# A change to a kernel

A Trainium2 kernel in raw Bass. Each change is traced through the code before it is run; then its result is given, and at the end why.

## The inputs

The reference program's inputs, by name, type and shape:

~~~text
x: float32 [2, 2048, 512]
ctx_2048: float32 [2, 154, 1024]
L0_attn_Wqkv: float32 [512, 1536]
L0_attn_bqkv: float32 [1536]
L0_attn_Wproj: float32 [512, 512]
L0_attn_bproj: float32 [512]
L0_attn_mapping: int32 [2048]
L0_xattn_Wq: float32 [512, 1024]
L0_xattn_Wkv: float32 [1024, 2048]
L0_xattn_null_kv: float32 [2, 64]
L0_xattn_Wout: float32 [1024, 512]
L0_xattn_ln_scale: float32 [512]
L0_xattn_ln_bias: float32 [512]
L0_ffn_Wr: float32 [512, 8]
L0_ffn_br: float32 [8]
L0_ffn_W1: float32 [8, 512, 512]
L0_ffn_b1: float32 [8, 512]
L0_ffn_W2: float32 [8, 512, 512]
L0_ffn_b2: float32 [8, 512]
~~~

## The kernel

This version passes the check below. Parts that the changes do not touch are left out, as marked.

~~~python
import concourse.bass as bass
from concourse import mybir
from concourse.alu_op_type import AluOpType as ALU
from contextlib import ExitStack
F32 = mybir.dt.float32
F32R = mybir.dt.float32r
I32 = mybir.dt.int32
ACT = mybir.ActivationFunctionType
AX = mybir.AxisListType
P = 128
B, M, D = 2, 2048, 512
T = B * M
NT = T // P
G = 4
NG = NT // G
KD = D // P
H1, D1, SEG, DIL, BLK = 16, 32, 128, 4, 64
NSEG = M // SEG
NKEY = SEG // DIL
# ... lines 20 to 26 left out
PW = 160
INNER = H2 * D2
KI = INNER // P
# ... lines 30 to 35 left out
def need(eng, sem, value):
    if not isinstance(value, int) or value > 0:
        eng.wait_ge(sem, value)
def hold(eng, sem, value):
    if not isinstance(value, int) or value > 0:
        eng.wait_ge(sem, value)
        eng.nop(nofuse=True)
# ... lines 43 to 47 left out
def decoder_kernel(nc, x, ctx, wqkv, bqkv, wproj, bproj, mapping, wq2, wkv2, null_kv, wout, ln_scale, ln_bias,
                   wr, br, w1, b1, w2, b2, out):
    x_rows = x.rearrange("b t d -> (b t) d")
    x_tiles = x_rows.rearrange("(n p) d -> p n d", p=P)
    out_rows = out.rearrange("b t d -> (b t) d")
    out_tiles = out_rows.rearrange("(n p) d -> p n d", p=P)
    x1_dram = nc.dram_tensor("x1_scratch", (T, D), F32, kind="Internal").ap()
    x1_tiles = x1_dram.rearrange("(n p) d -> p n d", p=P)
    slots_dram = nc.dram_tensor("slot_rows", (2 * T, ROW), F32, kind="Internal").ap()
    slot_tiles = slots_dram.rearrange("(n p) d -> p n d", p=P)
    with ExitStack() as keep:
        def sb(name, shape, dt=F32, stack=keep):
            return stack.enter_context(nc.sbuf_tensor(name, shape, dt))
        taken = []
        def sem(name):
            taken.append(nc.alloc_semaphore(name=name))
            return taken[-1]
        def release_sems():
# ... lines 66 to 72 stand in the diff
        head_mask = sb("head_mask", [P, 4])
        minus_half = sb("minus_half", [P, 4])
        rev = sb("rev", [P, E])
        token_int = sb("token_int", [P, NT], I32)
        token_f = sb("token_f", [P, NT])
# ... lines 78 to 85 left out
        stage_a = ExitStack()
        with stage_a:
            wq_h = sb("wq_h", [P, KD, D], F32R, stage_a)
            wq_l = sb("wq_l", [P, KD, D], F32R, stage_a)
            wp_h = sb("wp_h", [P, KD, D], F32R, stage_a)
            wp_l = sb("wp_l", [P, KD, D], F32R, stage_a)
            bproj_b = sb("bproj_b", [P, D], F32, stage_a)
            bq_col = sb("bq_col", [P, KD], F32, stage_a)
            k1 = sb("k1", [P, KD, B * NSEG, NKEY], F32, stage_a)
# ... lines 95 to 101 stand in the diff
                      null_kv, ln_scale, ln_bias, wr, br, slot_tiles, ident, upper, ones, head_mask, minus_half, rev,
                      token_int, token_f, bproj_b, lns_b, lnb_b, br_b, wr_sb, k2, v2_main, v2_rest,
# ... lines 104 to 110 stand in the diff
        with ExitStack() as st:
            cross_attention(nc, sem, lambda *a: sb(*a, stack=st), bank, x1_tiles, out_tiles, slots_dram, wq2, wout,
                            ident, upper, ones, minus_half, rev, token_int, token_f, lns_b, lnb_b, br_b, wr_sb, k2,
                            v2_main, v2_rest)
        keys_values.close()
        release_sems()
        with ExitStack() as st:
            experts(nc, sem, lambda *a: sb(*a, stack=st), bank, slot_tiles, out_rows, w1, b1, w2, b2, ident,
                    minus_half)
def setup(nc, sem, sb, bank, x_rows, ctx, wqkv, bqkv, wproj, bproj, mapping, wkv2, null_kv, ln_scale, ln_bias, wr, br,
          slot_tiles, ident, upper, ones, head_mask, minus_half, rev, token_int, token_f, bproj_b, lns_b, lnb_b, br_b,
          wr_sb, k2, v2_main, v2_rest, wq_h, wq_l, wp_h, wp_l, bq_col, k1, v1, idx_all, head_pick, head_spread,
# ... lines 123 to 136 left out
    v_tmp = sb("v_tmp", [P, 2, D])
    v_last = v_tmp[:, :, :].rearrange("p a d -> p (a d)")
# ... lines 139 to 150 left out
    maps_loaded, biases_loaded = sem("maps_loaded"), sem("biases_loaded")
    ctx_loaded = [sem("ctx_loaded0"), sem("ctx_loaded1"), sem("ctx_loaded_rest")]
    raw_loaded = [sem("raw_loaded0"), sem("raw_loaded1")]
    raw_high, raw_low = sem("raw_high"), sem("raw_low")
    keys_zeroed, spread_made = sem("keys_zeroed"), sem("spread_made")
    zeroed, masks, tables = sem("zeroed"), sem("masks"), sem("tables")
    ctx_zeroed, null_k_loaded, null_v_loaded = sem("ctx_zeroed"), sem("null_k_loaded"), sem("null_v_loaded")
    prefilled, empty_made, rest_placed = sem("prefilled"), sem("empty_made"), sem("rest_placed")
    turned, turned_high, turned_low = sem("turned"), sem("turned_high"), sem("turned_low")
    kv_done, block_done, kv_evac = sem("kv_done"), sem("block_done"), sem("kv_evac")
    xk_loaded, xk_stats, xk_aggr, xk_eps = sem("xk_loaded"), sem("xk_stats"), sem("xk_aggr"), sem("xk_eps")
    xk_rstd, xk_norm, v_done, v_biased = sem("xk_rstd"), sem("xk_norm"), sem("v_done"), sem("v_biased")
    v_copied, v_copied_act = sem("v_copied"), sem("v_copied_act")
# ... lines 164 to 174 left out
    CR = 3 * 2
# ... lines 176 to 178 left out
    with block as block:
        @block.sync
        def _(sp):
            def load(u):
                src, chunks, _, _ = units[u]
                need(sp, raw_low, u - 1)
                sp.dma_start(raw[:, u % 2, :].rearrange("p (k n) -> p k n", k=chunks),
                             src.rearrange("(k p) n -> p k n", p=P)).then_inc(raw_loaded[u % 2], 16)
# ... lines 187 to 192 left out
            with nc.allow_non_contiguous_dma(reason="small tables by column"):
                sp.dma_start(kmap[:, :], mapping.rearrange("(n p f) -> p n f", p=P, f=DIL)[:, :, 0])\
                    .then_inc(maps_loaded, 16)
                for b in range(B):
                    sp.dma_start(map_raw[:, b * 16:(b + 1) * 16],
                                 mapping.rearrange("(n p) -> p n", p=P)).then_inc(maps_loaded, 16)
                    sp.dma_start(seg_raw[0:1, b * 32:(b + 1) * 32],
                                 mapping.rearrange("(a n f) -> a n f", a=1, f=BLK)[:, :, 0]).then_inc(maps_loaded, 16)
            load(1)
            with nc.allow_non_contiguous_dma(reason="small biases by column"):
# ... lines 203 to 205 left out
                sp.dma_start(bproj_b[:, :], bproj.partition_broadcast(P)).then_inc(biases_loaded, 16)
# ... lines 207 to 229 left out
            sp.dma_start(slot_tiles[:, 0:NT, :],
                         empty_row[:, :].rearrange("p (a d) -> p a d", a=1).to_broadcast([P, NT, ROW]))\
# ... lines 232 to 235 left out
        def _(pool):
            pool.memset(ctx_sb[:, 2, :], 0.0).then_inc(ctx_zeroed, 1)
            pool.memset(ident[:, :], 0.0).then_inc(masks, 1)
            pool.memset(upper[:, :], 1.0).then_inc(masks, 1)
            pool.memset(head_mask[:, :], 1.0).then_inc(masks, 1)
            pool.memset(ones[:, :], 1.0).then_inc(masks, 1)
            pool.memset(minus_half[:, :], -0.5).then_inc(masks, 1)
            pool.wait_ge(masks, 5)
            pool.affine_select(out=ident[:, :], in_=ident[:, :], compare_op=ALU.not_equal, fill=1.0, base=0,
                               pattern=[[-1, P]], channel_multiplier=1).then_inc(masks, 1)
            pool.affine_select(out=upper[:, :], in_=upper[:, :], compare_op=ALU.is_ge, fill=0.0, base=0,
                               pattern=[[1, P]], channel_multiplier=-1).then_inc(masks, 1)
            pool.affine_select(out=head_mask[:, :], in_=head_mask[:, :], compare_op=ALU.is_ge, fill=0.0, base=0,
                               pattern=[[-32, 4]], channel_multiplier=1).then_inc(masks, 1)
            pool.wait_ge(masks, 8)
            pool.affine_select(out=head_mask[:, :], in_=head_mask[:, :], compare_op=ALU.is_ge, fill=0.0, base=31,
                               pattern=[[32, 4]], channel_multiplier=-1).then_inc(masks, 1)
            pool.iota(token_int[:, :], pattern=[[P, NT]], base=0, channel_multiplier=1).then_inc(masks, 1)
            pool.memset(v_tmp[:, 0, :], 0.0).then_inc(masks, 1)
# ... lines 255 to 261 stand in the diff
                pool.wait_ge(turned, CR + 4 * b)
                for n in range(4):
                    pool.indirect_dma_start(out=xk[:, n, :], out_offset=None, in_=x_rows,
                                            in_offset=bass.IndirectOffsetOnAxis(ap=kidx[:, b, n:n + 1], axis=0))\
                        .then_inc(xk_loaded, 16)
                pool.wait_ge(xk_eps, b + 1)
                pool.tensor_tensor(rstd[:, :], var_eps[:, :], minus_half[:, :], ALU.pow).then_inc(xk_rstd, 1)
        @block.scalar
        def _(act):
            def split(u):
# ... lines 272 to 274 left out
                act.activation(units[u][2], raw[:, u % 2, :].rearrange("p (k n) -> p k n", k=units[u][1]), ACT.Copy)\
                    .then_inc(raw_high, 1)
            def turn(r):
                act.wait_ge(turned, r + 1)
                if r < CR:
                    dst = ct_h[:, 4 * (r % 2):4 * (r % 2) + 4, (r // 2) * P:(r // 2 + 1) * P]
                else:
                    dst = xkt[(r - CR) // 4][0][:, :, ((r - CR) % 4) * P:((r - CR) % 4 + 1) * P]
                act.activation(dst, bank[r % 2][:, :].rearrange("p (k t) -> p k t", k=4), ACT.Copy)\
# ... lines 284 to 290 left out
            for n in range(NC):
                split(n + 1)
                for c in range(HB if n < KB else 3):
                    act.wait_ge(kv_done, m + 1)
                    src = bank[2 + m % 3]
# ... lines 296 to 306 left out
                    elif c < 2:
                        last = act.activation(v2_main[:, c, (n - KB) * CB:(n - KB + 1) * CB], src[:, 0:CB], ACT.Copy)
                    else:
                        act.wait_ge(spread_made, 1)
                        last = act.activation(v_last[0:64, (n - KB) * CB:(n - KB + 1) * CB], src[0:64, 0:CB], ACT.Copy)
# ... lines 312 to 317 left out
            for s in range(2):
                rows = slice(s * D2, (s + 1) * D2)
                act.activation(k2[rows, :, :, s, LC:L2],
                               null_k[rows, 0:1].rearrange("p (a b c) -> p a b c", a=1, b=1)
                               .to_broadcast([D2, B, KI, 1]), ACT.Copy, scale=SCALE2)
            split(NC + 1)
            act.wait_ge(biases_loaded, 16 * 8)
            for b in range(B):
                for c in range(KD):
                    act.wait_ge(kv_done, m + 1)
                    act.activation(k1[:, c, b * NSEG:b * NSEG + NSEG, :],
                                   bank[2 + m % 3][:, :].rearrange("p (s k) -> p s k", s=NSEG), ACT.Identity,
                                   bias=bk_col[:, c:c + 1]).then_inc(kv_evac, 1)
                    m += 1
                    if b == 0:
                        turn(CR + 4 + c)
                for n in range(4):
# ... lines 335 to 345 stand in the diff
                    split(NC + 3)
            act.wait_ge(null_v_loaded, 16 * 4 * B)
        @block.vector
        def _(dve):
# ... lines 350 to 353 left out
            def split(u):
                dve.wait_ge(raw_high, u + 1)
                dve.tensor_tensor(units[u][3], raw[:, u % 2, :].rearrange("p (k n) -> p k n", k=units[u][1]),
                                  units[u][2].bitcast(F32), ALU.subtract)\
                    .then_inc(raw_low, 1)
            def turn(r):
                dve.wait_ge(turned_high, r + 1)
                if r < CR:
                    cols = (slice(None), slice(4 * (r % 2), 4 * (r % 2) + 4), slice((r // 2) * P, (r // 2 + 1) * P))
                    high, low = ct_h[cols], ct_l[cols]
                else:
                    cols = (slice(None), slice(None), slice(((r - CR) % 4) * P, ((r - CR) % 4 + 1) * P))
                    high, low = (a[cols] for a in xkt[(r - CR) // 4])
                dve.tensor_tensor(low, bank[r % 2][:, :].rearrange("p (k t) -> p k t", k=4), high.bitcast(F32),
                                  ALU.subtract).then_inc(turned_low, 1)
            def norm(b):
# ... lines 370 to 380 left out
                for n in range(4):
                    dve.tensor_scalar(xk[:, n, :], xk[:, n, :], mv[:, n, 0:1], rstd[:, n:n + 1], ALU.subtract,
                                      ALU.mult).then_inc(xk_norm, 1)
# ... lines 384 to 402 left out
            dve.wait_ge(masks, 10)
            dve.tensor_copy(token_f[:, :], token_int[:, :])
            dve.tensor_copy(head_pick[:, :].rearrange("p (h d) -> p h d", h=4),
                            head_mask[:, :].rearrange("p (h d) -> p h d", d=1).to_broadcast([P, 4, 8]))
            dve.wait_ge(masks, 12)
            dve.tensor_copy(head_spread[:, :, :].rearrange("p c m -> p (c m)"), v_tmp[:, 0, :])\
# ... lines 409 to 422 left out
            for b in range(B):
                for n in range(4):
                    i = 4 * b + n
                    dve.wait_ge(v_done, i + 1)
                    need(dve, v_copied, i - 1)
                    need(dve, v_copied_act, i - 1)
                    dve.tensor_tensor(v_tmp[:, i % 2, :], bank[5 + i % 2][:, :], bv_b[:, :], ALU.add)\
# ... lines 430 to 440 stand in the diff
                    split(NC + 3)
        @block.tensor
        def _(pe):
            pe.wait_ge(masks, 9)
            def turn(r, src):
                need(pe, turned_low, r - 1)
                for k in range(4):
                    last = pe.transpose(bank[r % 2][:, k * P:(k + 1) * P], src(k), ident[:, :])
# ... lines 449 to 457 left out
            for n in range(NC):
                pe.wait_ge(raw_low, n + 1)
                for c in range(HB if n < KB else 3):
                    need(pe, kv_evac, m - 2)
                    for k in range(KC):
                        if n < KB:
                            w = [a[:, n % 2, k, c * P:(c + 1) * P] for a in (wc_h, wc_l)]
                            last = product(pe, bank[2 + m % 3][:, 0:CTX_COLS], w,
# ... lines 466 to 477 left out
            for b in range(B):
# ... lines 479 to 481 left out
                for c in range(KD):
                    need(pe, kv_evac, m - 2)
                    for k in range(KD):
                        w = [a[:, k, c * P:(c + 1) * P] for a in wkv_a[0]]
                        last = product(pe, bank[2 + m % 3][:, :], w, [a[:, k, :] for a in (xkt_h, xkt_l)], k == 0,
# ... lines 487 to 492 left out
                for n in range(4):
                    i = 4 * b + n
                    need(pe, v_biased, i - 1)
                    for k in range(KD):
                        t = [a[:, k, n * P:(n + 1) * P] for a in (xkt_h, xkt_l)]
# ... lines 498 to 516 stand in the diff
    at_l = sb("a_at_l", [P, 2, KD, P], F32R)
    xr = sb("a_xr", [P, G, D])
    stats = sb("a_stats", [P, G, 6])
    mv = sb("a_mv", [P, G, 2])
    var_eps = sb("a_var_eps", [P, G])
# ... lines 522 to 534 stand in the diff
        with eng.Fori(1, NG - 2) as i:
            step(i)
        for i in (NG - 2, NG - 1, NG):
            step(i)
    def there(i):
        return not isinstance(i, int) or 0 <= i < NG
    def tiled(n):
        return not isinstance(n, int) or 0 <= n < NT
# ... lines 543 to 545 left out
    with block as block:
        @block.sync
        def _(sp):
            def step(i):
                for t in range(G):
                    n = G * i + t
                    k = (t + 2) % G
                    if tiled(n - 2):
                        need(sp, s["x1_made"], n - 1)
                        sp.dma_start(x1_tiles[:, n - 2, :], xr[:, k, :]).then_inc(x1_stored[k], 16)
                    if tiled(n + 2):
                        need(sp, x1_stored[k], 16 * (i if t < 2 else i + 1))
                        sp.dma_start(xr[:, k, :], x_tiles[:, n + 2, :]).then_inc(xr_loaded[k], 16)
            step(-2)
            run(sp, step)
            for t in range(G):
# ... lines 562 to 586 stand in the diff
                    n = G * i + t
                    m, k = n + 7, (t + 3) % G
                    early = isinstance(n, int) and n < 0
                    if tiled(n + 1) and not early:
                        values(n + 1, t + 1)
                    if tiled(n + 2) and not early:
                        keys(n + 2, t)
                    if tiled(n):
                        hold(pool, xr_loaded[t], 16 * (i + 1))
                        pool.tensor_tensor(xr[:, t, :], xr[:, t, :], bproj_b[:, :], ALU.add)\
                            .then_inc(s["res_biased"], 1)
                    if there(i + 2):
                        hold(pool, s["x_turned"], G * (i + 1) + t + 1)
# ... lines 600 to 602 left out
            def gather(m, k):
                hold(pool, s["slot_tables"], m + 1)
                pool.indirect_dma_start(out=xg[:, k, :], out_offset=None, in_=x_rows,
                                        in_offset=bass.IndirectOffsetOnAxis(ap=idx[:, k:k + 1], axis=0))\
                    .then_inc(s[f"gathered{k}"], 16)
            def power(m, k):
                hold(pool, s["eps_done"], m + 1)
                pool.tensor_tensor(rstd[:, k:k + 1], var_eps[:, k:k + 1], minus_half[:, 0:1], ALU.pow)\
# ... lines 611 to 613 left out
            keys(0, 0)
            keys(1, 1)
            values(0, 0)
# ... lines 617 to 620 left out
        def _(act):
            def expo(n, t):
                need(act, s["s_shifted"], n + 1)
                act.activation(prob[:, t % G, :], prob[:, t % G, :], ACT.Exp, scale=SCALE1).then_inc(s["s_exp"], 1)
            def q_copy(i, c):
                need(act, s["q_done"], KD * i + c + 1)
                act.activation(qt[:, c, :], q_bank[c % 2][:, :], ACT.Identity, bias=bq_col[:, c:c + 1])\
# ... lines 628 to 643 stand in the diff
                        if t == 1:
                            xt_copy(i + 1, 2)
                        elif t > 1:
                            q_copy(i + 1, 2 * (t - 2))
                    if tiled(n):
                        need(act, s["recip_spread"], n + 1)
                        act.activation(recip_t[:, :], r_bank[:, :], ACT.Copy).then_inc(s["recip_evac"], 1)
                        need(act, s["a_norm"], n + 1)
                        act.activation(at_h[:, t % 2, :, :], mixed[:, :].rearrange("p (c t) -> p c t", c=KD),
                                       ACT.Copy).then_inc(s["a_high"], 1)
# ... lines 654 to 662 left out
        def _(dve):
            def table(m, k):
                dve.tensor_scalar(idx[:, k:k + 1], idx_all[:, bass.ds(m, 1)], 0, None, ALU.add)\
                    .then_inc(s["slot_tables"], 1)
            def row_stats(m, k, group):
                need(dve, s[f"gathered{k}"], 16 * (group + 1))
                dve.bn_stats(stats[:, k, :], xg[:, k, :]).then_inc(s["stats_done"], 1)
                hold(dve, s["stats_done"], m + 1)
                dve.bn_aggr(mv[:, k, :], stats[:, k, :]).then_inc(s["aggr_done"], 1)
                need(dve, s["aggr_done"], m + 1)
                dve.tensor_scalar(var_eps[:, k:k + 1], mv[:, k, 1:2], EPS1, None, ALU.add).then_inc(s["eps_done"], 1)
            def norm(m, k):
                need(dve, s["rstd_done"], m + 1)
# ... lines 676 to 691 stand in the diff
                for t in range(G):
                    n = G * i + t
                    m, k = n + 7, (t + 3) % G
                    if there(i + 2):
                        need(dve, s[f"gathered{t}"], 16 * (i + 2))
                        table(n + 8, t)
                    if tiled(n - 2):
                        need(dve, s["proj_done"], n - 1)
                        need(dve, s["res_biased"], n - 1)
                        r = (t + 2) % G
                        dve.tensor_tensor(xr[:, r, :], o_bank[:, :], xr[:, r, :], ALU.add).then_inc(s["x1_made"], 1)
                    if t == 0 and there(i + 1):
                        xt_copy(i + 1, 0)
                    if tiled(n):
                        need(dve, s["sum_done"], n + 1)
                        dve.tensor_scalar(total[:, :], sum_bank[:, 0:P], EPS_SUM, None, ALU.add)\
# ... lines 708 to 716 stand in the diff
                        xt_copy(i + 1, 2)
# ... lines 718 to 724 stand in the diff
                        need(dve, s["a_high"], n + 1)
                        dve.tensor_tensor(at_l[:, t % 2, :, :], mixed[:, :].rearrange("p (c t) -> p c t", c=KD),
                                          at_h[:, t % 2, :, :].bitcast(F32), ALU.subtract).then_inc(s["a_low"], 1)
                    if t < 2 and there(i + 1):
                        xt_copy(i + 1, 2 * t + 1)
# ... lines 730 to 737 left out
            for k in range(G):
                norm(k, k)
            run(dve, step)
        @block.tensor
# ... lines 742 to 785 stand in the diff
                need(pe, s["q_evac"], KD * i + c - 1)
                for k in range(KD):
                    last = product(pe, q_bank[c % 2][:, :], [a[:, k, c * P:(c + 1) * P] for a in (wq_h, wq_l)],
                                   [a[:, k, :] for a in (xt_h, xt_l)], k == 0, k == KD - 1)
                last.then_inc(s["q_done"], 1)
            def project(n, t, first, end):
                if first == 0:
                    need(pe, s["a_low"], n + 1)
                    need(pe, s["x1_made"], n)
                for c in range(first, end):
                    last = product(pe, o_bank[:, :], [a[:, t % 2, c, :] for a in (at_h, at_l)],
                                   [a[:, c, :] for a in (wp_h, wp_l)], c == 0, c == KD - 1)
                if end == KD:
                    last.then_inc(s["proj_done"], 1)
            def step(i):
                for t in range(G):
                    n = G * i + t
                    if t == 0 and there(i + 1):
                        turn_x(i + 1, 0)
# ... lines 805 to 833 stand in the diff
    wq_h, wq_l = sb("b_wq_h", [P, KD, INNER], F32R), sb("b_wq_l", [P, KD, INNER], F32R)
    wo_h, wo_l = sb("b_wo_h", [P, KI, D], F32R), sb("b_wo_l", [P, KI, D], F32R)
    xn = sb("b_xn", [P, G, D])
    xt_h, xt_l = sb("b_xt_h", [P, KD, G * P], F32R), sb("b_xt_l", [P, KD, G * P], F32R)
    qt = sb("b_qt", [P, KI, G * P])
    prob = sb("b_prob", [P, 2, 4, PW, 4])
    raw = prob[:, :, :, :, :].rearrange("p a g k h -> p (a g k h)")[:, 0:2 * 2048].rearrange("p (a n) -> p a n", a=2)
# ... lines 841 to 847 left out
    neg_top, total, recip = sb("b_neg_top", [P, 2, H2]), sb("b_total", [P, 2, H2]), sb("b_recip", [P, 2, H2])
# ... lines 849 to 856 left out
    before = sb("b_before", [P, G + 1, E])
# ... lines 858 to 864 left out
    s = {n: sem("b_" + n) for n in names}
    raw_loaded = [sem("b_raw_loaded0"), sem("b_raw_loaded1")]
    x2_stored = [sem("b_x2_stored0"), sem("b_x2_stored1")]
    ln = {k: {n: sem(f"b_{k}_{n}") for n in ("stats", "aggr", "eps", "rstd")} for k in kinds}
    pt_bank, s_bank, q_bank, o_bank, w_bank, x_bank = bank[0:2], bank[2:4], bank[4], bank[5], bank[6], bank[7]
# ... lines 870 to 891 left out
    def tiled(n):
        return not isinstance(n, int) or 0 <= n < NT
# ... lines 894 to 896 left out
    with block as block:
        @block.sync
        def _(sp):
            def load_weights():
                for u, (src, _, _) in enumerate(units):
                    need(sp, s["raw_low"], u - 1)
                    sp.dma_start(raw[:, u % 2, :].rearrange("p (k n) -> p k n", k=4),
                                 src.rearrange("(k p) n -> p k n", p=P)).then_inc(raw_loaded[u % 2], 16)
            def step(i, *_):
                if isinstance(i, int) and i == -1:
                    load_weights()
                for t in range(G):
# ... lines 909 to 918 left out
                    if there(i + 2):
                        need(sp, s["x_turned"], G * (i + 1) + t + 1)
                        sp.dma_start(xn[:, t, :], x1_tiles[:, G * (i + 2) + t, :]).then_inc(s[f"x_loaded{t}"], 16)
                    if tiled(n):
                        need(sp, s["x2_made"], n)
                        sp.dma_start(xr[:, :], x1_tiles[:, n, :]).then_inc(s["xr_loaded"], 16)
# ... lines 925 to 928 left out
        def _(pool):
# ... lines 930 to 933 left out
            def step(i, *_):
                for t in range(G):
# ... lines 936 to 941 left out
                    if tiled(n - 1):
# ... lines 943 to 945 left out
                        pool.tensor_tensor(x2t, x2t, lns_b[:, :], ALU.mult).then_inc(s["w_scaled"], 1)
# ... lines 947 to 963 left out
        def _(act):
# ... lines 965 to 968 left out
            def expo(n, t, j):
# ... lines 970 to 975 left out
                last.then_inc(s["s_exp"], 1)
            def q_copy(i, c):
                need(act, s["q_done"], KI * i + c + 1)
                src = w_bank if isinstance(i, int) and i == 0 and c % 2 else q_bank
                act.activation(qt[:, c, :], src[:, :], ACT.Copy).then_inc(s["q_evac"], 1)
# ... lines 981 to 987 left out
            def xt_copy(i, k):
                need(act, s["x_turned"], G * i + k + 1)
                act.activation(xt_h[:, :, k * P:(k + 1) * P], x_bank[:, :].rearrange("p (k t) -> p k t", k=KD),
                               ACT.Copy).then_inc(s["x_high"], 1)
            def ot_copy(n, u):
                need(act, s["o_done"], 2 * n + u + 1)
                act.activation(ot_h[:, 4 * u:4 * u + 4, :], ot_bank[u][:, :].rearrange("p (c t) -> p c t", c=4),
                               ACT.Copy).then_inc(s["ot_high"], 1)
# ... lines 996 to 1027 left out
        def _(dve):
            dve.memset(before[:, :, :], 0.0)
            def split(u):
                dve.wait_ge(s["raw_high"], u + 1)
                dve.tensor_tensor(units[u][2], raw[:, u % 2, :].rearrange("p (k n) -> p k n", k=4),
                                  units[u][1].bitcast(F32), ALU.subtract).then_inc(s["raw_low"], 1)
            def norm_stats(kind, count, src, eps):
                dve.bn_stats(stats[kind][:, :], src).then_inc(ln[kind]["stats"], 1)
# ... lines 1036 to 1050 left out
            def xt_copy(i, k):
                need(dve, s["x_high"], G * i + k + 1)
                dve.tensor_tensor(xt_l[:, :, k * P:(k + 1) * P], x_bank[:, :].rearrange("p (k t) -> p k t", k=KD),
                                  xt_h[:, :, k * P:(k + 1) * P].bitcast(F32), ALU.subtract)\
                    .then_inc(s["x_low"], 1)
            def scale(n, t, g):
                need(dve, s["s_exp"], PS * n + 2 * g + 2)
                heads = recip[:, t % 2, 4 * g:4 * g + 4]
                dve.reciprocal(heads, total[:, t % 2, 4 * g:4 * g + 4]).then_inc(s["s_recip"], 1)
# ... lines 1060 to 1063 left out
            def ot_copy(n, u):
                need(dve, s["ot_high"], 2 * n + u + 1)
                dve.tensor_tensor(ot_l[:, 4 * u:4 * u + 4, :], ot_bank[u][:, :].rearrange("p (c t) -> p c t", c=4),
                                  ot_h[:, 4 * u:4 * u + 4, :].bitcast(F32), ALU.subtract).then_inc(s["ot_low"], 1)
# ... lines 1068 to 1092 left out
            def route_slots(i):
# ... lines 1094 to 1096 left out
                pos, keep, slot = c4["pos4"][:, :], c4["keep4"][:, :], c4["slot4"][:, :]
# ... lines 1098 to 1121 left out
            def step(i, *_):
                for t in range(G):
                    n = G * i + t
                    if isinstance(i, int) and i == -1:
                        if t == 2:
# ... lines 1127 to 1129 left out
                            dve.memset(prob[:, :, :, L2:PW, :], 0.0).then_inc(s["padded"], 1)
                    def top(j):
# ... lines 1132 to 1205 left out
        def _(pe):
            def turn_p(n, t, u):
# ... lines 1208 to 1212 left out
                for k in range(4):
                    src = prob[:, t % 2, k, P:PW, :].rearrange("p k h -> p (k h)") if u == 0 else \
# ... lines 1215 to 1217 left out
            def scores(n, t, b, j):
                need(pe, s["s_exp"], PS * n + j - 1)
                if t % G == 0:
                    need(pe, s["q_evac"], 2 * n + j + 1)
                pe.matmul(s_bank[j % 2][:, 0:2 * L2], qt[:, j, (t % G) * P:(t % G + 1) * P],
                          k2[:, b, j, :, :].rearrange("p h k -> p (h k)"), start=True, stop=True)\
                    .then_inc(s["s_done"], 1)
            def values(n, b, g):
                need(pe, s["pt_evac"], 3 * n + 1)
                evac, value = ((s["pt_evac_act"], 2 * n + 1), (s["pt_evac"], 3 * n + 2),
                               (s["pt_evac_act"], 2 * n + 2), (s["pt_evac"], 3 * n + 3))[g]
                need(pe, evac, value)
                for c in range(2):
                    o = (2 * (g % 2) + c) * P
                    pe.matmul(ot_bank[g // 2][:, o:o + P], v2_rest[:, b, g, c * P:(c + 1) * P], pt[:, g, :], start=True,
                              stop=False)
                    for h in range(2):
                        head = 4 * g + 2 * c + h
                        last = pe.matmul(ot_bank[g // 2][h * D2:(h + 1) * D2, o:o + P],
                                         v2_main[:, b, head * D2:(head + 1) * D2], pt[:, 4 + head, :], start=False,
                                         stop=True)
                if g % 2:
                    last.then_inc(s["o_done"], 1)
# ... lines 1241 to 1342 left out
def experts(nc, sem, sb, bank, slot_tiles, out_rows, w1, b1, w2, b2, ident, minus_half):
# ... lines 1344 to 1352 left out
    xt_h, xt_l = sb("c_xt_h", [P, KD, G * P], F32R), sb("c_xt_l", [P, KD, G * P], F32R)
# ... lines 1354 to 1361 left out
    s = {n: sem("c_" + n) for n in names}
    h_bank, x_bank, o_bank = bank[0:2], bank[2:4], bank[4:6]
# ... lines 1364 to 1375 left out
    with block as block:
        @block.sync
        def _(sp):
# ... lines 1379 to 1401 left out
        def _(pool):
            def prepare(e, par):
                hold(pool, s["eps_done"], e + 1)
                pool.tensor_tensor(rstd[:, :], var_eps[:, :], minus_half[:, :], ALU.pow).then_inc(s["rstd_done"], 1)
# ... lines 1406 to 1422 left out
        def _(act):
# ... lines 1424 to 1445 left out
            def work(e, par, more):
                hold(act, s[f"b_loaded{par}"], 32 * (times(e, par) + 1))
                for c in range(KD):
# ... lines 1449 to 1453 left out
                    act.activation(ht_h[:, c, :], h[:, c % 2, :], ACT.Copy).then_inc(s["h_high"], 1)
# ... lines 1455 to 1463 left out
        def _(dve):
# ... lines 1465 to 1475 left out
            def norm(e, par):
                need(dve, s["rstd_done"], e + 1)
                dve.tensor_tensor(gain[:, :], rstd[:, :], rows[:, par, :, D], ALU.mult).then_inc(s["gain_done"], 1)
                need(dve, s["gain_done"], e + 1)
                need(dve, s["x_turned"], G * e)
                for k in range(G):
                    dve.tensor_scalar(y[:, k, :], rows[:, par, k, 0:D], mv[:, k, 0:1], gain[:, k:k + 1],
                                      ALU.subtract, ALU.mult).then_inc(s["normed"], 1)
            def weights(e, par, m):
                need(dve, s["w_high"], 2 * e + m + 1)
                dve.tensor_tensor(w_l[:, par, m, :, :], raw[:, m, :].rearrange("p (k n) -> p k n", k=KD),
                                  w_h[:, par, m, :, :].bitcast(F32), ALU.subtract).then_inc(s["w_low"], 1)
# ... lines 1488 to 1493 left out
            def xt_copy(e, k):
                need(dve, s["x_high"], G * e + k + 1)
                dve.tensor_tensor(xt_l[:, :, k * P:(k + 1) * P],
                                  x_bank[k % 2][:, :].rearrange("p (k t) -> p k t", k=KD),
                                  xt_h[:, :, k * P:(k + 1) * P].bitcast(F32), ALU.subtract)\
                    .then_inc(s["x_low"], 1)
# ... lines 1500 to 1511 left out
            def finish(e, par, k):
# ... lines 1513 to 1516 left out
                dve.scalar_tensor_tensor(res[:, k, :], o_bank[k % 2][:, :], gate[:, par, k:k + 1],
                                         base[:, par, k, :], ALU.mult, ALU.add).then_inc(s["res_made"], 1)
# ... lines 1519 to 1540 left out
        def _(pe):
# ... lines 1542 to 1591 left out
~~~

## The check

Each version is built for the chip and then run in the instruction-level simulator with its race detector on. The run must end, and the outputs must be finite and agree with the reference within bounds. A version can fail by a data race, a semaphore race, a deadlock, NaN or inf, wrong values, a read of memory that it has not written, or a refusal by the build. The simulator fills memory that was never written with NaN and refuses most reads of bytes that still belong to an earlier tile.

## Change 1, to the kernel above

~~~diff
--- before.py
+++ after.py
@@ -66,7 +66,8 @@
             nc.clear_and_free_semaphores(taken)
             nc.all_engine_barrier()
             taken.clear()
-        bank = [keep.enter_context(nc.psum_tensor(f"bank{n}", [P, 512], F32)) for n in range(8)]
+        banks = keep.enter_context(nc.psum_tensor("bank", [P, 8, 512], F32))
+        bank = [banks[:, n, :] for n in range(8)]
         ident = sb("ident", [P, P])
         upper = sb("upper", [P, P])
         ones = sb("ones", [P, P])
@@ -95,7 +96,7 @@
             v1 = sb("v1", [P, B * NSEG, KD * D1], F32, stage_a)
             idx_all = sb("idx_all", [P, NT], I32, stage_a)
             head_pick = sb("head_pick", [P, 32], F32, stage_a)
-            head_spread = sb("head_spread", [P, KD, P], F32R, stage_a)
+            head_spread = sb("head_spread", [P, KD, P], F32, stage_a)
             seg_tab = sb("seg_tab", [1, T // BLK], I32, stage_a)
             with ExitStack() as st:
                 setup(nc, sem, lambda *a: sb(*a, stack=st), bank, x_rows, ctx, wqkv, bqkv, wproj, bproj, mapping, wkv2,
@@ -104,7 +105,7 @@
                       wq_h, wq_l, wp_h, wp_l, bq_col, k1, v1, idx_all, head_pick, head_spread, seg_tab)
             release_sems()
             with ExitStack() as st:
-                self_attention(nc, sem, lambda *a: sb(*a, stack=st), bank, x_rows, x_tiles, x1_tiles, ident, head_mask,
+                self_attention(nc, sem, lambda *a: sb(*a, stack=st), banks, x_rows, x_tiles, x1_tiles, ident, head_mask,
                                minus_half, bproj_b, wq_h, wq_l, wp_h, wp_l, bq_col, k1, v1, idx_all, head_pick,
                                head_spread, seg_tab)
         release_sems()
@@ -255,7 +256,7 @@
             pool.wait_ge(masks, 11)
             spread = v_tmp[:, 0, :].rearrange("p (c h d) -> p c h d", c=4, h=4)
             pool.affine_select(out=spread, in_=spread, compare_op=ALU.not_equal, fill=1.0, base=0,
-                               pattern=[[-32, 4], [-8, 4], [0, 32]], channel_multiplier=1).then_inc(masks, 1)
+                               pattern=[[-8, 4], [-32, 4], [0, 32]], channel_multiplier=1).then_inc(masks, 1)
             pool.memset(k2[:, :, :, :, :], 0.0).then_inc(keys_zeroed, 1)
             pool.wait_ge(tables, 1)
             for b in range(B):
@@ -335,11 +336,9 @@
                     i = 4 * b + n
                     act.wait_ge(v_biased, i + 1)
                     for s in range(4):
-                        for h in (2, 3):
-                            last = act.activation(
-                                v1[32 * h:32 * h + 32, b * NSEG + 4 * n + s, :].rearrange("p (c d) -> p c d", c=KD),
-                                v_tmp[32 * s:32 * s + 32, i % 2, :].rearrange("p (c h d) -> p c h d", c=KD, h=4)
-                                [:, :, h, :], ACT.Copy)
+                        for c in (2, 3):
+                            last = act.activation(v1[32 * c:32 * c + 32, b * NSEG + 4 * n + s, :],
+                                                  v_tmp[32 * s:32 * s + 32, i % 2, c * P:(c + 1) * P], ACT.Copy)
                     last.then_inc(v_copied_act, 1)
                 if b == 0:
                     split(NC + 2)
@@ -430,11 +429,9 @@
                         .then_inc(v_biased, 1)
                     dve.wait_ge(v_biased, i + 1)
                     for s in range(4):
-                        for h in (0, 1):
-                            last = dve.tensor_copy(
-                                v1[32 * h:32 * h + 32, b * NSEG + 4 * n + s, :].rearrange("p (c d) -> p c d", c=KD),
-                                v_tmp[32 * s:32 * s + 32, i % 2, :].rearrange("p (c h d) -> p c h d", c=KD, h=4)
-                                [:, :, h, :])
+                        for c in (0, 1):
+                            last = dve.tensor_copy(v1[32 * c:32 * c + 32, b * NSEG + 4 * n + s, :],
+                                                   v_tmp[32 * s:32 * s + 32, i % 2, c * P:(c + 1) * P])
                     last.then_inc(v_copied, 1)
                 if b == 0:
                     split(NC + 2)
@@ -498,19 +495,18 @@
                         last = product(pe, bank[5 + i % 2][:, :], t,
                                        [a[:, k, :] for a in wkv_a[1]], k == 0, k == KD - 1)
                     last.then_inc(v_done, 1)
-def self_attention(nc, sem, sb, bank, x_rows, x_tiles, x1_tiles, ident, head_mask, minus_half, bproj_b, wq_h, wq_l,
+def self_attention(nc, sem, sb, banks, x_rows, x_tiles, x1_tiles, ident, head_mask, minus_half, bproj_b, wq_h, wq_l,
                    wp_h, wp_l, bq_col, k1, v1, idx_all, head_pick, head_spread, seg_tab):
     idx = sb("a_idx", [P, G], I32)
     xg = sb("a_xg", [P, G, D])
     xt_h = sb("a_xt_h", [P, KD, G * P], F32R)
     xt_l = sb("a_xt_l", [P, KD, G * P], F32R)
     qt = sb("a_qt", [P, KD, G * P])
-    k_block = sb("a_k_block", [P, 4, KD, 4, NKEY])
-    v_block = sb("a_v_block", [P, 4, KD, 4, D1])
+    k_seg = sb("a_k_seg", [P, 4, KD, NKEY])
+    v_seg = sb("a_v_seg", [P, 4, KD * D1])
     prob = sb("a_prob", [P, G, D])
     top = sb("a_top", [P, G, 2 * KD])
     total, recip = sb("a_total", [P, P]), sb("a_recip", [P, P])
-    recip_h, recip_l = sb("a_recip_h", [P, P], F32R), sb("a_recip_l", [P, P], F32R)
     recip_t = sb("a_recip_t", [P, D])
     mixed = sb("a_mixed", [P, D])
     at_h = sb("a_at_h", [P, 2, KD, P], F32R)
@@ -522,13 +518,14 @@
     rstd = sb("a_rstd", [P, G])
     names = ("slot_tables gathered0 gathered1 gathered2 gathered3 stats_done aggr_done eps_done rstd_done normed "
              "x_turned x_high x_low q_done q_evac k_ready v_ready s_done s_top s_shifted s_exp a_done sum_done "
-             "sum_eps sum_recip recip_high recip_low recip_spread recip_evac a_norm a_high a_low proj_done x1_made "
+             "sum_eps sum_recip recip_spread recip_evac a_norm a_high a_low proj_done x1_made "
              "res_biased").split()
     s = {n: sem("a_" + n) for n in names}
     xr_loaded = [sem(f"a_xr_loaded{t}") for t in range(G)]
     x1_stored = [sem(f"a_x1_stored{t}") for t in range(G)]
-    x_bank, q_bank, s_bank, sum_bank, a_bank, o_bank, r_bank = (bank[0], bank[1:3], bank[3], bank[4], bank[5],
-                                                                bank[6], bank[7])
+    s_banks, a_banks = banks[:, 0:4, 0:P], banks[:, 0:4, P:2 * P]
+    sum_bank, r_bank, o_bank = banks[:, 4, :], banks[:, 4, :], banks[:, 5, :]
+    x_bank, q_bank = ([banks[:, 6, :], banks[:, 7, :]] for _ in range(2))
     def run(eng, step):
         for i in (-1, 0):
             step(i)
@@ -562,25 +559,20 @@
                 sp.wait_ge(x1_stored[t], 16 * NG)
         @block.gpsimd
         def _(pool):
-            def spread(dst, src):
-                return pool.tensor_tensor(dst, src, head_mask[:, :].rearrange("p (a h d) -> p a h d", a=1, d=1)
-                                          .to_broadcast([P, KD, 4, 32]), ALU.mult)
             def segment(n, j):
                 return pool.value_load(seg_tab[0:1, bass.ds(2 * n + j, 1)], min_val=0, max_val=B * NSEG - 1)
             def values(n, t):
                 hold(pool, s["a_done"], n - 1)
                 for j in range(2):
                     g = segment(n, j)
-                    ins = spread(v_block[:, 2 * (t % 2) + j, :, :, :],
-                                 v1[:, bass.ds(g, 1), :].rearrange("p a (c d) -> p c a d", c=KD)
-                                 .to_broadcast([P, KD, 4, D1]))
+                    ins = pool.tensor_copy(v_seg[:, 2 * (t % 2) + j:2 * (t % 2) + j + 1, :], v1[:, bass.ds(g, 1), :])
                 ins.then_inc(s["v_ready"], 1)
             def keys(n, t):
                 hold(pool, s["s_done"], n - 1)
                 for j in range(2):
                     g = segment(n, j)
-                    ins = spread(k_block[:, 2 * (t % 2) + j, :, :, :],
-                                 k1[:, :, bass.ds(g, 1), :].to_broadcast([P, KD, 4, NKEY]))
+                    ins = pool.tensor_copy(k_seg[:, 2 * (t % 2) + j, :, :].rearrange("p c (a k) -> p c a k", a=1),
+                                           k1[:, :, bass.ds(g, 1), :])
                 ins.then_inc(s["k_ready"], 1)
             def step(i):
                 for t in range(G):
@@ -628,16 +620,13 @@
                     .then_inc(s["q_evac"], 1)
             def xt_copy(i, k):
                 need(act, s["x_turned"], G * i + k + 1)
-                act.activation(xt_h[:, :, k * P:(k + 1) * P], x_bank[:, :].rearrange("p (k t) -> p k t", k=KD),
+                act.activation(xt_h[:, :, k * P:(k + 1) * P], x_bank[k % 2][:, :].rearrange("p (k t) -> p k t", k=KD),
                                ACT.Copy).then_inc(s["x_high"], 1)
             def step(i):
                 for t in range(G):
                     n = G * i + t
                     if t == 0 and there(i + 1):
                         xt_copy(i + 1, 0)
-                    if tiled(n):
-                        need(act, s["sum_recip"], n + 1)
-                        act.activation(recip_h[:, :], recip[:, :], ACT.Copy).then_inc(s["recip_high"], 1)
                     if t < 3 and tiled(n + 1):
                         expo(n + 1, t + 1)
                     if there(i + 1):
@@ -676,16 +665,17 @@
                 dve.tensor_scalar(xg[:, k, :], xg[:, k, :], mv[:, k, 0:1], rstd[:, k:k + 1], ALU.subtract,
                                   ALU.mult).then_inc(s["normed"], 1)
             def shift(n, t):
-                s3 = s_bank[:, :].rearrange("p (c q) -> p c q", q=BLK)
+                s3 = s_banks.rearrange("p h (j q) -> p h j q", q=BLK)
                 need(dve, s["s_done"], n + 1)
-                dve.tensor_reduce(top[:, t % G, :], s3, AX.X, ALU.max).then_inc(s["s_top"], 1)
+                dve.tensor_reduce(top[:, t % G, :].rearrange("p (h j) -> p h j", j=2), s3, AX.X, ALU.max).then_inc(s["s_top"], 1)
                 need(dve, s["s_top"], n + 1)
-                dve.tensor_tensor(prob[:, t % G, :].rearrange("p (c q) -> p c q", q=BLK), s3,
-                                  top[:, t % G, :].rearrange("p (c q) -> p c q", q=1)
-                                  .to_broadcast([P, 2 * KD, BLK]), ALU.subtract).then_inc(s["s_shifted"], 1)
+                dve.tensor_tensor(prob[:, t % G, :].rearrange("p (h j q) -> p h j q", j=2, q=BLK), s3,
+                                  top[:, t % G, :].rearrange("p (h j q) -> p h j q", j=2, q=1)
+                                  .to_broadcast([P, 4, 2, BLK]), ALU.subtract).then_inc(s["s_shifted"], 1)
             def xt_copy(i, k):
                 need(dve, s["x_high"], G * i + k + 1)
-                dve.tensor_tensor(xt_l[:, :, k * P:(k + 1) * P], x_bank[:, :].rearrange("p (k t) -> p k t", k=KD),
+                dve.tensor_tensor(xt_l[:, :, k * P:(k + 1) * P],
+                                  x_bank[k % 2][:, :].rearrange("p (k t) -> p k t", k=KD),
                                   xt_h[:, :, k * P:(k + 1) * P].bitcast(F32), ALU.subtract)\
                     .then_inc(s["x_low"], 1)
             def step(i):
@@ -708,9 +698,6 @@
                             .then_inc(s["sum_eps"], 1)
                         need(dve, s["sum_eps"], n + 1)
                         dve.reciprocal(recip[:, :], total[:, :]).then_inc(s["sum_recip"], 1)
-                        need(dve, s["recip_high"], n + 1)
-                        dve.tensor_tensor(recip_l[:, :], recip[:, :], recip_h[:, :].bitcast(F32), ALU.subtract)\
-                            .then_inc(s["recip_low"], 1)
                     if t < 3 and tiled(n + 1):
                         shift(n + 1, t + 1)
                     if t == 1 and there(i + 1):
@@ -718,7 +705,9 @@
                     if tiled(n):
                         need(dve, s["a_done"], n + 1)
                         need(dve, s["recip_evac"], n + 1)
-                        dve.tensor_tensor(mixed[:, :], a_bank[:, :], recip_t[:, :], ALU.mult).then_inc(s["a_norm"], 1)
+                        dve.tensor_tensor(mixed[:, :].rearrange("p (c t) -> p c t", c=KD), a_banks,
+                                          recip_t[:, :].rearrange("p (c t) -> p c t", c=KD), ALU.mult)\
+                            .then_inc(s["a_norm"], 1)
                     if normed_in(i, t):
                         row_stats(m, k, i + 2 if t else i + 1)
                     if tiled(n):
@@ -742,44 +731,49 @@
         def _(pe):
             def sums(n, t):
                 need(pe, s["s_exp"], n + 1)
-                need(pe, s["sum_eps"], n)
-                for c in range(KD):
-                    last = pe.matmul(sum_bank[32 * c:32 * c + 32, 0:P], head_pick[:, :],
-                                     prob[:, t, c * P:(c + 1) * P], start=True, stop=True)
+                need(pe, s["recip_evac"], n)
+                for h in range(4):
+                    last = pe.matmul(sum_bank[32 * h:32 * h + 32, 0:P], head_pick[:, :],
+                                     prob[:, t, h * P:(h + 1) * P], start=True, stop=True)
                 last.then_inc(s["sum_done"], 1)
-            def scores(n, t):
-                need(pe, s["k_ready"], n + 1)
-                need(pe, s["s_shifted"], n)
-                for c in range(KD):
-                    for j in range(2):
-                        o = c * P + BLK * j
-                        last = pe.matmul(s_bank[:, o:o + BLK], k_block[:, 2 * (t % 2) + j, c, :, :],
-                                         qt[:, c, (t % G) * P + BLK * j:(t % G) * P + BLK * (j + 1)], start=True,
-                                         stop=True)
+            def scores(n, t, after):
+                hold(pe, s["k_ready"], n + 1)
+                hold(pe, s["s_shifted"], n)
+                hold(pe, s["a_norm"], after)
+                for j in range(2):
+                    for c in range(KD):
+                        for h in range(4):
+                            heads, keys = slice(32 * h, 32 * h + 32), slice(32 * c, 32 * c + 32)
+                            last = pe.matmul(s_banks[keys, h, BLK * j:BLK * (j + 1)],
+                                             k_seg[heads, 2 * (t % 2) + j, c, :],
+                                             qt[heads, c, (t % G) * P + BLK * j:(t % G) * P + BLK * (j + 1)],
+                                             start=True, stop=True)
                 last.then_inc(s["s_done"], 1)
-            def values(n, t):
-                need(pe, s["v_ready"], n + 1)
-                need(pe, s["a_norm"], n)
-                for c in range(KD):
-                    for j in range(2):
-                        o = c * P + BLK * j
-                        last = pe.matmul(a_bank[:, o:o + BLK], v_block[:, 2 * (t % 2) + j, c, :, :],
-                                         prob[:, t, o:o + BLK], start=True, stop=True)
+            def values(n, t, after):
+                hold(pe, s["v_ready"], n + 1)
+                hold(pe, s["s_exp"], n + 1)
+                hold(pe, s["s_shifted"], after)
+                for j in range(2):
+                    for h in range(4):
+                        for c in range(KD):
+                            heads, keys = slice(32 * h, 32 * h + 32), slice(32 * c, 32 * c + 32)
+                            o = h * P + BLK * j
+                            last = pe.matmul(a_banks[heads, c, BLK * j:BLK * (j + 1)],
+                                             v_seg[keys, 2 * (t % 2) + j, heads], prob[keys, t, o:o + BLK],
+                                             start=True, stop=True)
                 last.then_inc(s["a_done"], 1)
             def turn_x(i, k):
                 need(pe, s["normed"], G * i + k + 1)
-                need(pe, s["x_low"], G * i + k)
+                need(pe, s["x_low"], G * i + k - 1)
+                need(pe, s["q_evac"], KD * i)
                 for c in range(KD):
-                    last = pe.transpose(x_bank[:, c * P:(c + 1) * P], xg[:, k, c * P:(c + 1) * P], ident[:, :])
+                    last = pe.transpose(x_bank[k % 2][:, c * P:(c + 1) * P], xg[:, k, c * P:(c + 1) * P], ident[:, :])
                 last.then_inc(s["x_turned"], 1)
             def spread_recip(n):
-                need(pe, s["recip_low"], n + 1)
-                need(pe, s["recip_evac"], n)
+                need(pe, s["sum_recip"], n + 1)
                 for c in range(KD):
-                    pe.matmul(r_bank[:, c * P:(c + 1) * P], head_spread[:, c, :], recip_h[:, :], start=True,
-                              stop=False)
-                    last = pe.matmul(r_bank[:, c * P:(c + 1) * P], head_spread[:, c, :], recip_l[:, :],
-                                     start=False, stop=True)
+                    last = pe.matmul(r_bank[:, c * P:(c + 1) * P], head_spread[:, c, :], recip[:, :], start=True,
+                                     stop=True)
                 last.then_inc(s["recip_spread"], 1)
             def queries(i, c):
                 need(pe, s["x_low"], G * (i + 1))
@@ -805,29 +799,29 @@
                     if tiled(n):
                         sums(n, t)
                     if t < 3 and tiled(n + 1):
-                        scores(n + 1, t + 1)
-                    if tiled(n):
-                        values(n, t)
+                        scores(n + 1, t + 1, n)
                     if there(i + 1):
                         if t == 1:
                             turn_x(i + 1, 2)
                         elif t > 1:
                             queries(i + 1, 2 * (t - 2))
+                    if tiled(n - 1):
+                        project(n - 1, t + 1, 0, 1)
                     if tiled(n):
                         spread_recip(n)
                     if t == 3 and there(i + 1):
                         queries(i + 1, 3)
-                    if tiled(n - 1):
-                        project(n - 1, t + 1, 0, 1)
-                    if t == 3 and tiled(n + 1):
-                        need(pe, s["q_evac"], KD * (i + 2))
-                        scores(n + 1, t + 1)
+                    if tiled(n):
+                        values(n, t, n + 1 if t == 3 else n + 2)
                     if tiled(n - 1):
                         project(n - 1, t + 1, 1, KD)
                     if t == 2 and there(i + 1):
                         queries(i + 1, 1)
                     if t < 2 and there(i + 1):
                         turn_x(i + 1, 2 * t + 1)
+                    if t == 3 and tiled(n + 1):
+                        need(pe, s["q_evac"], KD * (i + 2))
+                        scores(n + 1, 0, n + 1)
             run(pe, step)
 def cross_attention(nc, sem, sb, bank, x1_tiles, out_tiles, slots_dram, wq2, wout, ident, upper, ones, minus_half, rev,
                     token_int, token_f, lns_b, lnb_b, br_b, wr_sb, k2, v2_main, v2_rest):
~~~

### Trace

**Step 1. Hunks in order.**
- PSUM: one tensor `banks` [P,8,512]; `bank[n]` becomes a view.
- `head_spread` becomes F32, and its select pattern swaps -32 and -8.
- `self_attention` receives `banks`.
- `v1` copies: partitions 32c, columns (h d).
- `k_block`/`v_block` become `k_seg` [P,4,4,32] and `v_seg` [P,4,128]; `recip_h`, `recip_l` and their semaphores go.
- Banks: scores in 0-3 columns 0:128, values in 0-3 columns 128:256, sums and spread in 4, o in 5, x and q share 6/7.
- Pool: masked spreads become copies.
- ACT/DVE: `xt_copy` uses `x_bank[k % 2]`; `shift` and `mixed` read four banks; recip splitting is removed.
- PE: sums, scores, values, `turn_x`, `spread_recip` and step order change.

**Step 2. Views and space.** `banks` takes 8 x 2048 = 16384 bytes per partition, all of PSUM, as eight tensors did. Each `bank[n]` starts on a bank edge and spans 512 fp32. Printed uses such as `bank[2 + m % 3][:, 0:CTX_COLS]` index a two-dimensional view. In SBUF the block buffers drop from 8192 to 2048 bytes each and 1024 bytes of recip halves go, so space shrinks.

**Step 3. Key and score layout.** `k1[:, c, seg, key]` has partition 32h+d. `k_seg[heads, slot, c, :]` is [32 d, 32 keys] and `qt[heads, c, ...]` is [32 d, 64], so `s_banks[keys, h, 64j:64j+64]` is [32,64] with keys at 32c. All 4x4 pairs and j=0,1 fill every partition and all 128 columns of banks 0-3 before `s_done`. The copy shapes agree: both sides [P,4,1,32] for keys, [P,1,128] for values.

**Step 4. Value layout.** `v_tmp[32s.., i%2, c*P:(c+1)*P]` holds (h d) for chunk c. ACT writes c=2,3 and DVE writes c=0,1, covering `v1` partitions 0 to 127. Then `v_seg[keys, slot, heads]` is [32 keys, 32 d] and `prob[keys, t, h*P+64j ...]` is the matching probability block. Output goes to `a_banks[heads, c, ...]`. `mixed` as (c t) therefore has partition (h d), as `wp` projection expects from `at`. The layout is consistent.

**Step 5. Sums and spread.** `head_pick[p, 8c+e]` is 1 for p//32 == c. Sum row 32h+8c+e is thus head h of chunk c. Does the spread select that row? The new pattern gives p - 8c - 32h, filled with 1 at zero, so output partition (h d), block c, takes row 32h+8c. For c=1,h=2 both sides give row 72. `head_spread` and `recip` are both F32; DVE fills the former before stage A's self attention begins.

**Step 6. Shift.** `s_banks` becomes [P,4,2,64]; the reduction yields [P,4,2] in `top`'s eight columns. The subtract has three free dimensions on each operand and only one PSUM input. The maximum still runs over 64 queries for each key, head and j, as before. `mixed` also has one PSUM input, with `recip_t` in SBUF.

**Step 7. Row tiles.** Can two row tiles write one bank? Scores read row group h and write bank h. Values read row group c and write bank c. Across both functions, row tile r writes only bank r. Full-row matmuls here write banks 4-7. The Trainium skill (TensorE: Matmul & The Clock Gate) permits operand and output starts at 0/32/64/96 and says MATMULs complete in program order. Every one of the scores and values matmuls is `start=True, stop=True`, so clearing the bits of banks 0-3 loses no open sum.

**Step 8. PE against DVE in banks 0-3.** PSUM must be guarded per bank and quadrant, whatever the columns. At n=5 (t=1):
- `scores(6, 2, 5)` holds `s_shifted` 6 (shift 5 read) and `a_norm` 5 (mixed 4 read).
- `values(5, 1, 7)` holds `s_shifted` 7, so shift 6 has finished reading.
- `mixed` 5 waits `a_done` 6; `scores(7)` holds `a_norm` 6.

At n=7 (t=3): `values(7, 3, 8)` holds `s_shifted` 8, then `scores(8, 0, 8)` holds `a_norm` 8. First trip: `scores(0,0,0)` has no hold beyond keys and q. Last: values(30) wants 32 shifts, values(31) also 32, the exact total. No gap appears.

**Step 9. Bank 4.** `sums(n)` waits `recip_evac` n, so ACT has read spread n-1. `spread_recip(n)` waits `sum_recip` n+1; that reciprocal waited `sum_eps`, whose instruction read the sum bank. The removed `recip_evac` wait is covered by sums, earlier on PE. Could DVE overwrite `recip` while PE reads it? Reciprocal n follows `sum_done` n+1, from a matmul completing after spread n-1; moreover `mixed` n-1 waited `recip_evac` n.

**Step 10. Banks 6/7.** `turn_x(i,k)` waits `x_low` Gi+k-1, covering tile k-2 in the same bank. For i=1,k=0 it wants 3, with `q_evac` 4 for group 0's four queries. `queries(i,c)` waits `x_low` G(i+1) and `q_evac` KD*i+c-1. Both users hand the banks over fully read. DVE's subtract waits `x_high`, so it follows ACT's read.

**Step 11. Buffer reuse.** `keys(n+2)` holds `s_done` n+1 (scores n) and `values(n+1)` holds `a_done` n (values n-1), each the slot's last reader. `qt` for the next group is written after `q_done`, raised after scores(n+1,3) on PE. `at_*` slot n%2 was last read by project(n-2), before values(n), whose `a_done` gates the rewrite. Only the second Pool copy increments; per core the first precedes it, and each core serves the same 16 partitions of both, so the first's share is not left to another core.

**Step 12. Deadlock.** For t<3: PE sums(n), scores(n+1); DVE reciprocal(n), shift(n+1); ACT expo(n+1); PE project head, spread, values(n); ACT recip copy; DVE `mixed`. At t=3, could values(n) wait on a later shift? It wants only n+1. Then `mixed` n frees scores(n+1). Project(n-1) wants `a_low` n and `x1_made` n-1; DVE makes the latter at the step's start. Queries(3) wants the copy of c=1; its ACT call, the t=3 `expo` and the t=3 `shift` lie in left-out lines. Printed dependencies contain no cycle.

**Step 13. Weighing.** No fault was found. The riskiest new access is values into banks that DVE reads for scores; `hold(pe, s["s_shifted"], after)` closes it, paired with `hold(pe, s["a_norm"], after)`. Remaining risk lies in the builder's handling of 32-row fp32 tiles at partition 96 and in unseen lines. The forecast is a pass.

Verdict before the run: it passes the check (chance of passing: 84 in 100).

### Result

The version passed the check. It also gave the right result on a Trainium2 chip.

## Why change 1 passed

A near version failed with a data race:

~~~text
PsumBankConflict: PSUM bank conflict (core 0): DVE READ(bank) and the earlier PE WRITE(bank) both use PSUM bank 0, partitions 0-31, and nothing orders them: the earlier instruction is PE instruction #829 and engine DVE is only synchronized with PE instructions through #824.
Prior Instruction I-3821 :  PE Matmult out=[dt.float32@bank_set:[[4096, 32], [1, 64]]] in=[dt.float32@a_qt_set+128:[[2048, 32], [1, 64]], dt.float32@a_k_seg_set+256:[[512, 32], [1, 32]]] start_tensor_calc=True stop_tensor_calc=True tile_size=(32, 32) tile_position=(0, 0) 
[cut]
~~~

From that version to this one:

~~~diff
--- before.py
+++ after.py
@@ -739,4 +739,5 @@
             def scores(n, t, after):
                 hold(pe, s["k_ready"], n + 1)
+                hold(pe, s["s_shifted"], n)
                 hold(pe, s["a_norm"], after)
                 for j in range(2):
@@ -796,8 +797,8 @@
                     if t == 0 and there(i + 1):
                         turn_x(i + 1, 0)
+                    if tiled(n):
+                        sums(n, t)
                     if t < 3 and tiled(n + 1):
                         scores(n + 1, t + 1, n)
-                    if tiled(n):
-                        sums(n, t)
                     if there(i + 1):
                         if t == 1:
~~~

The easiest place to break is the start of a group. At t=3, `scores(n + 1, 0, n + 1)` holds `a_norm` n+1. The next scores call, at t=0 for tile n+2, is `scores(n + 1, t + 1, n)` with its own n one higher, so it asks for that same `a_norm` value. For n=7: scores(8) and scores(9) both hold `a_norm` 8, which says nothing about shift 8. Scores(9) could overwrite scores(8) in banks 0-3 while DVE reads them.

This version closes it twice. `hold(pe, s["s_shifted"], n)` makes scores(9) wait for nine shifts, 0 to 8. `sums(n, t)` now stands before scores and waits `s_exp` n+1, which itself follows the shift.

The near version lacked both. Its message names `a_qt_set+128` and `a_k_seg_set+256`: t=1, j=0, c=h=0, the first matmul of such a scores call. PE #824 to #829 likely spans the end of the preceding scores, four transposes of `turn_x(i + 1, 0)`, then this write. The DVE reader is likely `shift` of the preceding tile; the message does not name it.

The rule comes from the message and the PSUM page: two engines on one bank and quadrant must be ordered, whatever the columns. The old kernel had `need(pe, s["s_shifted"], n)`.

The trace in hindsight. Step 8 decided it, with "`scores(6, 2, 5)` holds `s_shifted` 6"; that count is right. Its samples were n=5 and n=7, and it skipped the group's t=0 call, scores(9, 1, 8), where `a_norm` 8 is already met and only the shift wait and `sums` protect. Step 13 named the hold in `values` as the riskiest place; the near version's failure lay in `scores`. 

Step 12 rested partly on left-out lines for the t=3 `expo` and `shift`; the pass settles that the tested run ends. The doubt about 32-row fp32 tiles at partition 96 is settled too, in the build and by the correct chip run.

To carry over. When scores and values come to share PSUM banks and a wait on another reader is added, check at the first tile of each group that every call still waits for the previous tile's shift, since two successive calls may ask for the same `a_norm` value.
